# A change to a kernel

A Trainium2 kernel in Tile for eight cores. Each change is traced through the code before it is run; then its result is given, and at the end why.

## The inputs

From the reference program:

~~~python
kernel_name = 'mk_flamingo_gated_d1_seqx_r4_610644'
~~~

The reference program's inputs, by name, type and shape, before any split over the cores:

~~~text
x: bfloat16 [1, 2048, 256]
ctx_1024: bfloat16 [1, 1601, 256]
g_xattn: bfloat16 [1]
g_ffn: bfloat16 [1]
L0_xattn_Wq: bfloat16 [256, 32]
L0_xattn_bq: bfloat16 [32]
L0_xattn_Wk: bfloat16 [256, 32]
L0_xattn_bk: bfloat16 [32]
L0_xattn_Wv: bfloat16 [256, 32]
L0_xattn_bv: bfloat16 [32]
L0_xattn_Wo: bfloat16 [32, 256]
L0_xattn_bo: bfloat16 [256]
L0_ffn_router_w: bfloat16 [256, 8]
L0_ffn_router_b: bfloat16 [8]
L0_ffn_w1: bfloat16 [8, 256, 1024]
L0_ffn_b1: bfloat16 [8, 1024]
L0_ffn_w2: bfloat16 [8, 1024, 256]
L0_ffn_b2: bfloat16 [8, 256]
~~~

## The kernel

This version passes the check below.

~~~python
import concourse.bass as bass
import concourse.tile as tile
from concourse import mybir
from concourse.masks import make_identity
from concourse.kernels.custom_comms.mesh import tile_mesh_allgather_device, tile_mesh_alltoall_device
F32 = mybir.dt.float32
BF16 = mybir.dt.bfloat16
ACTF = mybir.ActivationFunctionType
ALU = mybir.AluOpType
AX = mybir.AxisListType
ENG = mybir.EngineType
S = 2048
SK = 1601
D = 256
NT = 13
E = 8
DFF = 1024
TOPK = 512
SCALE = 1.0 / (32.0 ** 0.5)
GROUPS = [list(range(8))]
NPASS = 5
LOCAL = 577
KW = [128, 128, 128, 128, 65, 128]
KWJ = [128, 128, 128, 128, 65] + [128] * 8
def input_shard_spec():
    return {"x": (None, ("core_a", "core_b", "hbm"), None)}
def kernel(tc, ins, outs):
    nc = tc.nc
    out = outs[0]
    ins = {k: v[:] for k, v in ins.items()}
    x = ins["x"][0]
    ctx = ins["ctx_1024"][0]
    with tc.sbuf_pool(name="const", bufs=1) as cp, \
            tc.sbuf_pool(name="work", bufs=2) as wp, \
            tc.manual_schedule(engines={ENG.PE, ENG.Activation, ENG.DVE, ENG.SP, ENG.Pool}):
        body(tc, nc, ins, out, x, ctx, cp, wp)
def body(tc, nc, ins, out, x, ctx, cp, wp):
    with tc.psum_pool(name="ps_h", bufs=2) as ps_h, \
            tc.psum_pool(name="ps_o", bufs=1) as ps_o, \
            tc.psum_pool(name="ps_m", bufs=1) as ps_m:
        x_sb = cp.tile([128, 2, D], BF16, name="x_sb")
        c_sb = cp.tile([128, 6, D], BF16, name="c_sb")
        wqkv = cp.tile([128, 3, 2, 32], BF16, name="wqkv")
        brow = cp.tile([1, 2, 32], BF16, name="brow")
        bvb = cp.tile([128, 32], BF16, name="bvb")
        wo = cp.tile([33, D], BF16, name="wo")
        gl = cp.tile([128, 2], BF16, name="gl")
        wr_b = cp.tile([128, 2, E], BF16, name="wr_b")
        rb_b = cp.tile([128, E], BF16, name="rb_b")
        b1n = cp.tile([64, 128], BF16, name="b1n")
        b2 = cp.tile([E, D], BF16, name="b2")
        warm = cp.tile([128, 1], F32, name="warm")
        dummy = cp.tile([128, 512], BF16, name="dummy")
        idb = cp.tile([128, 128], BF16, name="idb")
        make_identity(nc, idb[:])
        nc.gpsimd.dma_start(out=brow[:, 0], in_=ins["L0_xattn_bq"].unsqueeze(0))
        nc.gpsimd.dma_start(out=brow[:, 1], in_=ins["L0_xattn_bk"].unsqueeze(0))
        nc.vector.memset(warm[:], 0.0)
        nc.vector.memset(dummy[:], 0.0)
        wqa = cp.tile([128, 2, 2, 4, 32], BF16, name="wqa")
        nc.vector.memset(wqa[:], 0.0)
        rows = cp.tile([1, 6, 4, 32], BF16, name="rows")
        nc.vector.memset(rows[:], 0.0)
        for hh in range(4):
            nc.vector.memset(rows[:, hh, :, 1 + 4 * hh:5 + 4 * hh], 1.0)
        nc.vector.memset(rows[:, 5, :, 0:1], 1.0)
        ones = cp.tile([128, 128], BF16, name="ones")
        nc.vector.memset(ones[:], 1.0)
        va = cp.tile([128, 5, 8, 5], BF16, name="va")
        nc.vector.memset(va[:], 1.0)
        kvo = cp.tile([128, 168], BF16, name="kvo")
        nc.vector.memset(kvo[:, 128:168], 1.0)
        kvg = cp.tile([128, 8, 168], BF16, name="kvg")
        nc.scalar.dma_start(out=wqkv[:, 0], in_=ins["L0_xattn_Wq"].rearrange("(k p) c -> p k c", p=128))
        nc.scalar.dma_start(out=wqkv[:, 1], in_=ins["L0_xattn_Wk"].rearrange("(k p) c -> p k c", p=128))
        nc.scalar.activation(warm[:], warm[:], ACTF.Exp)
        nc.sync.dma_start(out=x_sb[:, 0], in_=x[0:128])
        nc.sync.dma_start(out=c_sb[:, 0:4], in_=ctx[0:512].rearrange("(t p) d -> p t d", p=128))
        nc.scalar.dma_start(out=wqkv[:, 2], in_=ins["L0_xattn_Wv"].rearrange("(k p) c -> p k c", p=128))
        nc.scalar.dma_start(out=bvb[:], in_=ins["L0_xattn_bv"].partition_broadcast(128))
        pid = nc.sync.partition_id()
        nc.sync.dma_start(out=c_sb[:, 5], in_=ctx[bass.ds(pid * 128 + LOCAL, 128)])
        nc.sync.dma_start(out=c_sb[0:65, 4], in_=ctx[512:LOCAL])
        nc.sync.dma_start(out=x_sb[:, 1], in_=x[128:256])
        w1 = [cp.tile([128, 2, DFF], BF16, name=f"w1_{e}") for e in range(E)]
        w2 = [cp.tile([128, 8, D], BF16, name=f"w2_{e}") for e in range(E)]
        def load_w1(e):
            nc.sync.dma_start(out=w1[e][:], in_=ins["L0_ffn_w1"][e].rearrange("(k p) f -> p k f", p=128))
        nc.sync.dma_start(out=b1n[:], in_=ins["L0_ffn_b1"].rearrange("e (f p) -> (e f) p", p=128))
        nc.sync.dma_start(out=wo[0:32], in_=ins["L0_xattn_Wo"])
        nc.sync.dma_start(out=wo[32:33], in_=ins["L0_xattn_bo"].unsqueeze(0))
        nc.sync.dma_start(out=gl[:, 0:1], in_=ins["g_xattn"].partition_broadcast(128))
        load_w1(0)
        nc.sync.dma_start(out=gl[:, 1:2], in_=ins["g_ffn"].partition_broadcast(128))
        nc.sync.dma_start(out=wr_b[:], in_=ins["L0_ffn_router_w"].rearrange("(k p) e -> p k e", p=128))
        nc.sync.dma_start(out=rb_b[:], in_=ins["L0_ffn_router_b"].partition_broadcast(128))
        nc.sync.dma_start(out=b2[:], in_=ins["L0_ffn_b2"])
        for e in range(1, E):
            load_w1(e)
        for e in range(E):
            nc.sync.dma_start(out=w2[e][:], in_=ins["L0_ffn_w2"][e].rearrange("(f p) d -> p f d", p=128))
        mhalf = cp.tile([128, 1], F32, name="mhalf")
        nc.gpsimd.memset(mhalf[:], -0.5)
        idf = cp.tile([128, 128], F32, name="idf")
        iot = cp.tile([128, NPASS, 32], F32, name="iot")
        io0 = cp.tile([128, 32], F32, name="io0")
        ots = [cp.tile([33, 128], BF16, name=f"ot{t}") for t in range(2)]
        def late_constants():
            make_identity(nc, idf[:])
            nc.gpsimd.iota(io0[:], [[1, 32]], base=0, channel_multiplier=0, allow_small_or_imprecise_dtypes=True)
            for i in range(NPASS):
                st = 32.0 ** -(i + 1)
                nc.gpsimd.tensor_scalar(iot[:, i], io0[:], st, -sum(32.0 ** -(k + 1) for k in range(i)), ALU.mult, ALU.add)
            for t in range(2):
                nc.gpsimd.memset(ots[t][32:33], 1.0)
        def stats(src):
            st = wp.tile([128, 6], F32, name="st", tag="st")
            mv = wp.tile([128, 2], F32, name="mv", tag="mv")
            nc.vector.bn_stats(st[:], src)
            nc.vector.bn_aggr(mv[:], st[:])
            rs = wp.tile([128, 1], F32, name="rs", tag="rs")
            ve = wp.tile([128, 1], F32, name="ve", tag="ve")
            nc.vector.tensor_scalar(ve[:], mv[:, 1:2], 1e-5, None, ALU.add)
            nc.gpsimd.tensor_tensor(rs[:], ve[:], mhalf[:], ALU.pow)
            return mv, rs
        cols = cp.tile([128, 6], F32, name="cols")
        xnt = cp.tile([128, 2, 2, 128], BF16, name="xnt")
        qbd = [cp.tile([128, 4, 128], BF16, name=f"qbd{t}") for t in range(2)]
        def qnorm(t):
            mv, rs = stats(x_sb[:, t])
            xn = wp.tile([128, D], BF16, name="xn", tag="xn")
            nc.vector.tensor_scalar(xn[:], x_sb[:, t], mv[:, 0:1], rs[:, 0:1], ALU.subtract, ALU.mult)
            return xn
        def qtr(t, xn):
            pxt = ps_m.tile([128, 2, 128], BF16, name="pxt", tag="m")
            for k in range(2):
                nc.tensor.transpose(pxt[:, k], xn[:, k * 128:(k + 1) * 128], idb[:])
            nc.vector.tensor_copy(xnt[:, t], pxt[:])
        def qproj(t):
            pq = ps_m.tile([128, 128], F32, name="pq", tag="m")
            for k in range(2):
                nc.tensor.matmul(pq[:], lhsT=wqa[:, 0, k].rearrange("p g r -> p (g r)"), rhs=xnt[:, t, k], start=k == 0, stop=k == 1)
            nc.vector.scalar_tensor_tensor(
                qbd[t][:], pq[:].unsqueeze(1).to_broadcast([128, 4, 128]), cols[:, 4:5],
                cols[:, 0:4].unsqueeze(2).to_broadcast([128, 4, 128]), ALU.add, ALU.mult)
        ct = cp.tile([128, 2, 6, 128], BF16, name="ct")
        kt = cp.tile([128, LOCAL], BF16, name="kt")
        ctf = ct[:].rearrange("p k t q -> p k (t q)")
        def kv_tr(pool, tag, js, act=False):
            n = len(js)
            w = sum(KW[j] for j in js)
            ptr = pool.tile([128, 2, n * 128], BF16, name="ptr", tag=tag)
            for i, j in enumerate(js):
                for k in range(2):
                    nc.tensor.transpose(ptr[:, k, i * 128:i * 128 + KW[j]], c_sb[0:KW[j], j, k * 128:(k + 1) * 128], idb[0:KW[j], 0:KW[j]])
            o = js[0] * 128
            if act:
                nc.vector.tensor_copy(ctf[:, 0, o:o + w], ptr[:, 0, 0:w])
                nc.scalar.copy(ctf[:, 1, o:o + w], ptr[:, 1, 0:w])
            else:
                nc.vector.tensor_copy(ctf[:, :, o:o + w], ptr[:, :, 0:w])
        def kv_k(pool, tag, js, dst, act=False):
            w = sum(KW[j] for j in js)
            o = js[0] * 128
            pk = pool.tile([128, w], F32, name="pk", tag=tag)
            for k in range(2):
                nc.tensor.matmul(pk[:], lhsT=wqa[:, 1, k].rearrange("p g r -> p (g r)"), rhs=ctf[:, k, o:o + w], start=k == 0, stop=k == 1)
            if act:
                nc.scalar.activation(dst, pk[:], ACTF.Identity, bias=cols[:, 5:6])
            else:
                nc.vector.tensor_scalar(dst, pk[:], cols[:, 5:6], None, ALU.add)
        def kv_v(pool, tag, js, dst):
            n = len(js)
            w = KW[js[0]]
            pv = pool.tile([128, n, 32], F32, name="pv", tag=tag)
            for i, j in enumerate(js):
                for k in range(2):
                    nc.tensor.matmul(pv[0:w, i], lhsT=ct[:, k, j, 0:w], rhs=wqkv[:, 2, k], start=k == 0, stop=k == 1)
            nc.vector.tensor_tensor(
                dst, pv[0:w, 0:n].rearrange("p t (h d) -> p t h d", h=8),
                bvb[0:w].rearrange("p (h d) -> p h d", h=8).unsqueeze(1).to_broadcast([w, n, 8, 4]), ALU.add)
        def ktile(j):
            return kt[:, j * 128:j * 128 + KWJ[j]] if j < 5 else kvg[:, j - 5, 0:128]
        def vtile(j, h):
            return va[0:KWJ[j], j, h] if j < 5 else kvg[:, j - 5, 128 + 5 * h:133 + 5 * h]
        x1 = cp.tile([128, 2, D], F32, name="x1")
        p_all = cp.tile([128, 2, E], F32, name="p_all")
        xtb = cp.tile([128, 2, 2, 128], BF16, name="xtb")
        tg = cp.tile([128, 2], F32, name="tg")
        wr = cp.tile([128, 2, E], F32, name="wr")
        rb = cp.tile([128, E], F32, name="rb")
        b1c = cp.tile([128, 64], F32, name="b1c")
        def scores(ps_s, t, j):
            w = KWJ[j]
            s = ps_s.tile([128, 2, 512], F32, name="s", tag="s")
            for half in range(2):
                g = 32 * (2 * (j % 2) + half)
                nc.tensor.matmul(s[0:w, half], lhsT=ktile(j)[g:g + 17],
                                 rhs=qbd[t][g:g + 17].rearrange("p h q -> p (h q)"), start=True, stop=True)
            ex = wp.tile([128, 8, 128], BF16, name="ex", tag="ex", bufs=3)
            nc.scalar.activation(ex[0:w].rearrange("p h q -> p (h q)"), s[0:w].rearrange("p a b -> p (a b)"), ACTF.Exp, scale=SCALE)
            return ex
        def av(o, ex, j):
            w = KWJ[j]
            for h in range(8):
                nc.tensor.matmul(o[:, h], lhsT=ex[0:w, h], rhs=vtile(j, h), start=(j == 0 and h == 0),
                                 stop=(j == NT - 1 and h == 7), skip_group_check=True)
        def post(t, o):
            r = wp.tile([128, 8], F32, name="r", tag="r")
            nc.vector.reciprocal(r[:], o[:, :, 4])
            on = wp.tile([128, 8, 4], BF16, name="on", tag="on")
            nc.vector.tensor_tensor(on[:], o[:, :, 0:4], r[:].unsqueeze(2).to_broadcast([128, 8, 4]), ALU.mult)
            yield
            pt = ps_m.tile([32, 128], BF16, name="pt", tag="m")
            nc.tensor.transpose(pt[:], on[:].rearrange("p h d -> p (h d)"), idb[:])
            nc.vector.tensor_copy(ots[t][0:32], pt[:])
            yield
            pp = ps_m.tile([128, D], F32, name="pp", tag="m")
            nc.tensor.matmul(pp[:], lhsT=ots[t][:], rhs=wo[:], start=True, stop=True)
            nc.vector.scalar_tensor_tensor(x1[:, t], pp[:], tg[:, 0:1], x_sb[:, t], ALU.mult, ALU.add)
            mv, rs = stats(x1[:, t])
            x2 = wp.tile([128, D], F32, name="x2", tag="x2")
            nc.vector.tensor_scalar(x2[:], x1[:, t], mv[:, 0:1], rs[:, 0:1], ALU.subtract, ALU.mult)
            yield
            px = ps_m.tile([128, 2, 128], F32, name="px", tag="m")
            for k in range(2):
                nc.tensor.transpose(px[:, k], x2[:, k * 128:(k + 1) * 128], idf[:])
            xtf = wp.tile([128, 2, 128], F32, name="xtf", tag="xtf")
            nc.vector.tensor_copy(xtb[:, t], px[:])
            nc.vector.tensor_copy(xtf[:], px[:])
            yield
            pl = ps_m.tile([128, E], F32, name="pl", tag="m")
            for k in range(2):
                nc.tensor.matmul(pl[:], lhsT=xtf[:, k], rhs=wr[:, k], start=k == 0, stop=k == 1)
            lg = wp.tile([128, E], F32, name="lg", tag="lg")
            nc.vector.tensor_tensor(lg[:], pl[:], rb[:], ALU.add)
            nm = wp.tile([128, 1], F32, name="nm", tag="nm")
            nc.vector.tensor_reduce(nm[:], lg[:], AX.X, ALU.max, negate=True)
            ss = wp.tile([128, 1], F32, name="ss", tag="ss")
            nc.scalar.activation(lg[:], lg[:], ACTF.Exp, bias=nm[:], accum_out=ss[:])
            rr = wp.tile([128, 1], F32, name="rr", tag="rr")
            nc.vector.reciprocal(rr[:], ss[:])
            nc.vector.tensor_scalar(p_all[:, t], lg[:], rr[:], None, ALU.mult)
        h1 = {}
        todo1 = [(t, g) for t in range(2) for g in range(16)]
        cnt = [0]
        def bank(name):
            cnt[0] += 1
            if ps_y is None or cnt[0] % 3 == 0:
                return ps_h.tile([128, 512], F32, name=name, tag="h")
            return ps_y.tile([128, 512], F32, name=name, tag="y")
        ps_y = None
        def mm1(eng, hbank=False):
            if not todo1:
                return
            t, g = todo1.pop(0)
            e, fq = divmod(g, 2)
            if fq == 0:
                h1[t, e] = cp.tile([128, 8, 128], BF16, name=f"h1_{t}_{e}")
            ht = h1[t, e]
            ph = (ps_h.tile([128, 512], F32, name="ph", tag="h") if hbank else bank("ph"))[:].rearrange("p (a b) -> p a b", a=4)
            for i in range(4):
                f = fq * 4 + i
                for k in range(2):
                    nc.tensor.matmul(ph[:, i], lhsT=w1[e][:, k, f * 128:(f + 1) * 128], rhs=xtb[:, t, k], start=k == 0, stop=k == 1)
            b = b1c[:, g * 4:g * 4 + 4]
            if eng == "v":
                hu = wp.tile([128, 4, 128], BF16, name="hu", tag="hu", bufs=2)
                nc.vector.tensor_tensor(hu[:], ph, b[:].unsqueeze(2).to_broadcast([128, 4, 128]), ALU.add)
                nc.vector.tensor_scalar(ht[:, fq * 4:fq * 4 + 4], hu[:], 0.0, None, ALU.max)
            else:
                for i in range(4):
                    nc.scalar.activation(ht[:, fq * 4 + i], ph[:, i], ACTF.Relu, bias=b[:, i:i + 1])
        def wcopy(i):
            for par in range(2):
                nc.vector.tensor_copy(wqa[:, i, :, 2 * par:2 * par + 2, 1:17],
                                      wqkv[:, i].rearrange("p k (h c) -> p k h c", h=2))
        mv, rs = stats(x_sb[:, 0])
        wcopy(0)
        wcopy(1)
        xn0 = wp.tile([128, D], BF16, name="xn", tag="xn")
        nc.vector.tensor_scalar(xn0[:], x_sb[:, 0], mv[:, 0:1], rs[:, 0:1], ALU.subtract, ALU.mult)
        for i in range(2):
            for par in range(2):
                nc.vector.tensor_copy(rows[:, 4 + i, 2 * par:2 * par + 2, 1:17], brow[:, i].rearrange("o (h c) -> o h c", h=2))
        with tc.psum_pool(name="ps_s", bufs=2) as ps_s:
            pd = ps_s.tile([128, 512], F32, name="pd", tag="s")
            for i in range(7):
                nc.tensor.matmul(pd[:], lhsT=dummy[:, 0:128], rhs=dummy[:], start=True, stop=True)
            loc = list(range(4))
            kv_tr(ps_h, "h", loc, act=True)
            qtr(0, xn0)
            pcol = ps_o.tile([128, 6], F32, name="pcol", tag="o")
            for c in range(6):
                nc.tensor.matmul(pcol[:, c:c + 1], lhsT=rows[:, c].rearrange("o g r -> o (g r)"), rhs=ones[0:1, 0:1], start=True, stop=True)
            nc.vector.tensor_copy(cols[:], pcol[:])
            kv_k(ps_h, "h", loc, kt[:, 0:512], act=True)
            qproj(0)
            kv_tr(ps_s, "s", [5])
            kv_k(ps_h, "h", [5], kvo[:, 0:128])
            kv_v(ps_o, "o", [5], kvo[:, 128:168].rearrange("p (t h d) -> p t h d", t=1, h=8)[:, :, :, 0:4])
            tile_mesh_allgather_device(tc, kvg[:], kvo[:], "R p f -> S p R f", replica_groups=GROUPS)
            late_constants()
            o = {}
            exs = {}
            seq = [(t, j) for t in range(2) for j in range(NT)]
            exs[0] = scores(ps_s, 0, 0)
            kv_v(ps_m, "m", loc, va[:, 0:4, :, 0:4])
            pend = {}
            gen = None
            for n, (t, j) in enumerate(seq):
                if n + 1 < len(seq):
                    exs[n + 1] = scores(ps_s, *seq[n + 1])
                if j == 0:
                    o[t] = ps_o.tile([128, 8, 5], F32, name="o", tag="o")
                av(o[t], exs.pop(n), j)
                if n == 0:
                    kv_tr(ps_h, "h", [4])
                if n == 1:
                    kv_k(ps_h, "h", [4], kt[:, 512:LOCAL])
                    kv_v(ps_m, "m", [4], va[0:65, 4:5, :, 0:4])
                    xn1 = qnorm(1)
                if n == 5:
                    qtr(1, xn1)
                if n == 6:
                    qproj(1)
                if n == 8:
                    nc.vector.tensor_copy(wr[:], wr_b[:])
                    nc.vector.tensor_copy(rb[:], rb_b[:])
                    pb1 = ps_m.tile([128, 64], BF16, name="pb1", tag="m")
                    nc.tensor.transpose(pb1[:], b1n[:], idb[0:64, 0:64])
                    nc.vector.tensor_copy(b1c[:], pb1[:])
                if n == 9:
                    nc.scalar.activation(tg[:], gl[:], ACTF.Tanh)
                if n == 12:
                    gen = post(0, o[0])
                    next(gen)
                if n in (13, 14, 17, 18):
                    next(gen, None)
                if n >= 18:
                    mm1("v")
            for k, _ in enumerate(post(1, o[1])):
                mm1("a")
                if k == 2:
                    mm1("a")
            ev = cp.tile([128, 8, 2], F32, name="ev")
            tile_mesh_alltoall_device(tc, ev[:], p_all[:], "R p t S -> S p R t", replica_groups=GROUPS)
        gt = cp.tile([128, 2, E], F32, name="gt")
        y = cp.tile([128, 2, D], BF16, name="y")
        with tc.psum_pool(name="ps_y", bufs=4, reuse_waits="tile") as ps_y:
            def mm2(t, e):
                py = (ps_y.tile([128, 512], F32, name="py", tag="y") if t == 0 else bank("py"))[:].rearrange("p (a b) -> p a b", a=2)
                for i in range(2):
                    for f in range(8):
                        nc.tensor.matmul(py[:, i], lhsT=h1[t, e + i][:, f], rhs=w2[e + i][:, f], start=f == 0, stop=f == 7)
                return py
            def gate(t, e, py):
                for i in range(2):
                    nc.vector.scalar_tensor_tensor(x1[:, t] if e + i < 7 else y[:, t], py[:, i], gt[:, t, e + i:e + i + 1], x1[:, t], ALU.mult, ALU.add)
            pys = []
            lo = cp.tile([128, NPASS + 1], F32, name="lo")
            nc.vector.memset(lo[:, 0:1], 0.0)
            for i in range(6):
                mm1("av"[i % 2])
            for i in range(NPASS):
                thr = wp.tile([128, 32], F32, name="thr", tag="thr")
                nc.vector.tensor_scalar(thr[:], iot[:, i], lo[:, i:i + 1], None, ALU.add)
                cm = wp.tile([128, 32, 16], BF16, name="cm", tag="cm")
                nc.vector.tensor_tensor(cm[:], ev[:].rearrange("p a b -> p (a b)").unsqueeze(1).to_broadcast([128, 32, 16]),
                                        thr[:].unsqueeze(2).to_broadcast([128, 32, 16]), ALU.is_ge)
                cn = wp.tile([128, 32], BF16, name="cn", tag="cn")
                with nc.allow_low_precision("counts up to 16 are exact in bf16"):
                    nc.vector.tensor_reduce(cn[:], cm[:], AX.X, ALU.add)
                pc = ps_o.tile([128, 32], F32, name="pc", tag="o")
                for eng in "ava":
                    if len(todo1) > 4:
                        mm1(eng)
                nc.tensor.matmul(pc[:], lhsT=ones[:], rhs=cn[:], start=True, stop=True)
                ok = wp.tile([128, 32], F32, name="ok", tag="ok")
                nk = wp.tile([128, 1], F32, name="nk", tag="nk")
                nc.vector.tensor_scalar(ok[:], pc[:], float(TOPK) - 0.5, None, ALU.is_ge, ALU.add, accum_out=nk[:])
                nc.vector.scalar_tensor_tensor(lo[:, i + 1:i + 2], nk[:], 32.0 ** -(i + 1), lo[:, i:i + 1], ALU.mult, ALU.add)
            mine = cp.tile([128, 1], F32, name="mine")
            nc.vector.tensor_scalar(mine[:], lo[:, NPASS:NPASS + 1], -sum(32.0 ** -(k + 1) for k in range(NPASS)), None, ALU.add)
            tha = cp.tile([128, 8, 1], F32, name="tha")
            tile_mesh_allgather_device(tc, tha[:], mine[:], "R p f -> S p R f", replica_groups=GROUPS)
            for i in range(4):
                pys.append(mm2(0, 2 * i))
                mm1("av"[i % 2], hbank=True)
            while todo1:
                mm1("a", hbank=True)
            nc.vector.tensor_tensor(gt[:], p_all[:], tha[:].rearrange("p a b -> p (b a)").unsqueeze(1).to_broadcast([128, 2, E]), ALU.is_ge)
            nc.vector.scalar_tensor_tensor(gt[:], gt[:], tg[:, 1:2], p_all[:], ALU.mult, ALU.mult)
            def bias2(t):
                pg = ps_m.tile([E, 128], F32, name="pg", tag="m")
                nc.tensor.transpose(pg[:], gt[:, t], idf[:])
                gtt = wp.tile([E, 128], BF16, name="gtt", tag="gtt")
                nc.vector.tensor_copy(gtt[:], pg[:])
                pb = ps_m.tile([128, D], F32, name="pb", tag="m")
                nc.tensor.matmul(pb[:], lhsT=gtt[:], rhs=b2[:], start=True, stop=True)
                nc.vector.tensor_tensor(x1[:, t], x1[:, t], pb[:], ALU.add)
            ya = cp.tile([128, 2, 8, D], BF16, name="ya")
            def send(t):
                tile_mesh_allgather_device(tc, ya[:, t], y[:, t], "R p d -> S p R d", replica_groups=GROUPS)
                nc.sync.dma_start(out=out[0].rearrange("(r t p) d -> t p r d", p=128, t=2)[t], in_=ya[:, t])
            for i, e in enumerate(range(0, E, 2)):
                if i == 0:
                    bias2(0)
                gate(0, e, pys[i])
            send(0)
            for i, e in enumerate(range(0, E, 2)):
                py = mm2(1, e)
                if i == 0:
                    bias2(1)
                gate(1, e, py)
            send(1)
~~~

## The check

Each version is built for the chip and then run in the instruction-level simulator with its race detector on. The run must end, and the outputs must be finite and agree with the reference within bounds. A version can fail by a data race, a semaphore race, a deadlock, NaN or inf, wrong values, a read of memory that it has not written, or a refusal by the build. The simulator fills memory that was never written with NaN and refuses most reads of bytes that still belong to an earlier tile. Tile gives a tile its slot at its first write; tiles of one tag take their slots in the order in which the code first writes them, while other ready work may be reordered; a deadlock over slots is found when the kernel is built.

## Change 1, to the kernel above

~~~diff
--- before.py
+++ after.py
@@ -143,9 +143,9 @@
             nc.vector.scalar_tensor_tensor(
                 qbd[t][:], pq[:].unsqueeze(1).to_broadcast([128, 4, 128]), cols[:, 4:5],
                 cols[:, 0:4].unsqueeze(2).to_broadcast([128, 4, 128]), ALU.add, ALU.mult)
-        ct = cp.tile([128, 2, 6, 128], BF16, name="ct")
+        ct = [cp.tile([128, 6, 128], BF16, name=f"ct{k}") for k in range(2)]
         kt = cp.tile([128, LOCAL], BF16, name="kt")
-        ctf = ct[:].rearrange("p k t q -> p k (t q)")
+        ctf = [c[:].rearrange("p t q -> p (t q)") for c in ct]
         def kv_tr(pool, tag, js, act=False):
             n = len(js)
             w = sum(KW[j] for j in js)
@@ -155,16 +155,17 @@
                     nc.tensor.transpose(ptr[:, k, i * 128:i * 128 + KW[j]], c_sb[0:KW[j], j, k * 128:(k + 1) * 128], idb[0:KW[j], 0:KW[j]])
             o = js[0] * 128
             if act:
-                nc.vector.tensor_copy(ctf[:, 0, o:o + w], ptr[:, 0, 0:w])
-                nc.scalar.copy(ctf[:, 1, o:o + w], ptr[:, 1, 0:w])
+                nc.vector.tensor_copy(ctf[0][:, o:o + w], ptr[:, 0, 0:w])
+                nc.scalar.copy(ctf[1][:, o:o + w], ptr[:, 1, 0:w])
             else:
-                nc.vector.tensor_copy(ctf[:, :, o:o + w], ptr[:, :, 0:w])
+                for k in range(2):
+                    nc.vector.tensor_copy(ctf[k][:, o:o + w], ptr[:, k, 0:w])
         def kv_k(pool, tag, js, dst, act=False):
             w = sum(KW[j] for j in js)
             o = js[0] * 128
             pk = pool.tile([128, w], F32, name="pk", tag=tag)
             for k in range(2):
-                nc.tensor.matmul(pk[:], lhsT=wqa[:, 1, k].rearrange("p g r -> p (g r)"), rhs=ctf[:, k, o:o + w], start=k == 0, stop=k == 1)
+                nc.tensor.matmul(pk[:], lhsT=wqa[:, 1, k].rearrange("p g r -> p (g r)"), rhs=ctf[k][:, o:o + w], start=k == 0, stop=k == 1)
             if act:
                 nc.scalar.activation(dst, pk[:], ACTF.Identity, bias=cols[:, 5:6])
             else:
@@ -175,7 +176,7 @@
             pv = pool.tile([128, n, 32], F32, name="pv", tag=tag)
             for i, j in enumerate(js):
                 for k in range(2):
-                    nc.tensor.matmul(pv[0:w, i], lhsT=ct[:, k, j, 0:w], rhs=wqkv[:, 2, k], start=k == 0, stop=k == 1)
+                    nc.tensor.matmul(pv[0:w, i], lhsT=ct[k][:, j, 0:w], rhs=wqkv[:, 2, k], start=k == 0, stop=k == 1)
             nc.vector.tensor_tensor(
                 dst, pv[0:w, 0:n].rearrange("p t (h d) -> p t h d", h=8),
                 bvb[0:w].rearrange("p (h d) -> p h d", h=8).unsqueeze(1).to_broadcast([w, n, 8, 4]), ALU.add)
@@ -246,7 +247,7 @@
         cnt = [0]
         def bank(name):
             cnt[0] += 1
-            if ps_y is None or cnt[0] % 3 == 0:
+            if ps_y is None or cnt[0] % 3:
                 return ps_h.tile([128, 512], F32, name=name, tag="h")
             return ps_y.tile([128, 512], F32, name=name, tag="y")
         ps_y = None
@@ -294,23 +295,22 @@
             for c in range(6):
                 nc.tensor.matmul(pcol[:, c:c + 1], lhsT=rows[:, c].rearrange("o g r -> o (g r)"), rhs=ones[0:1, 0:1], start=True, stop=True)
             nc.vector.tensor_copy(cols[:], pcol[:])
-            kv_k(ps_h, "h", loc, kt[:, 0:512], act=True)
             qproj(0)
-            kv_tr(ps_s, "s", [5])
+            kv_tr(ps_h, "h", [5])
+            kv_k(ps_s, "s", loc, kt[:, 0:512], act=True)
             kv_k(ps_h, "h", [5], kvo[:, 0:128])
+            seq = [(t, j) for t in range(2) for j in range(NT)]
+            exs = {0: scores(ps_s, 0, 0), 1: scores(ps_s, 0, 1)}
             kv_v(ps_o, "o", [5], kvo[:, 128:168].rearrange("p (t h d) -> p t h d", t=1, h=8)[:, :, :, 0:4])
             tile_mesh_allgather_device(tc, kvg[:], kvo[:], "R p f -> S p R f", replica_groups=GROUPS)
             late_constants()
             o = {}
-            exs = {}
-            seq = [(t, j) for t in range(2) for j in range(NT)]
-            exs[0] = scores(ps_s, 0, 0)
             kv_v(ps_m, "m", loc, va[:, 0:4, :, 0:4])
             pend = {}
             gen = None
             for n, (t, j) in enumerate(seq):
-                if n + 1 < len(seq):
-                    exs[n + 1] = scores(ps_s, *seq[n + 1])
+                if n + 2 < len(seq):
+                    exs[n + 2] = scores(ps_s, *seq[n + 2])
                 if j == 0:
                     o[t] = ps_o.tile([128, 8, 5], F32, name="o", tag="o")
                 av(o[t], exs.pop(n), j)
@@ -339,12 +339,7 @@
                     next(gen, None)
                 if n >= 18:
                     mm1("v")
-            for k, _ in enumerate(post(1, o[1])):
-                mm1("a")
-                if k == 2:
-                    mm1("a")
-            ev = cp.tile([128, 8, 2], F32, name="ev")
-            tile_mesh_alltoall_device(tc, ev[:], p_all[:], "R p t S -> S p R t", replica_groups=GROUPS)
+                    mm1("v")
         gt = cp.tile([128, 2, E], F32, name="gt")
         y = cp.tile([128, 2, D], BF16, name="y")
         with tc.psum_pool(name="ps_y", bufs=4, reuse_waits="tile") as ps_y:
@@ -358,10 +353,17 @@
                 for i in range(2):
                     nc.vector.scalar_tensor_tensor(x1[:, t] if e + i < 7 else y[:, t], py[:, i], gt[:, t, e + i:e + i + 1], x1[:, t], ALU.mult, ALU.add)
             pys = []
+            for k, _ in enumerate(post(1, o[1])):
+                if k < 3:
+                    pys.append(mm2(0, 2 * k))
+            ev = cp.tile([128, 8, 2], F32, name="ev")
+            tile_mesh_alltoall_device(tc, ev[:], p_all[:], "R p t S -> S p R t", replica_groups=GROUPS)
             lo = cp.tile([128, NPASS + 1], F32, name="lo")
             nc.vector.memset(lo[:, 0:1], 0.0)
-            for i in range(6):
-                mm1("av"[i % 2])
+            mm1("a")
+            mm1("v")
+            mm1("a")
+            mm1("v")
             for i in range(NPASS):
                 thr = wp.tile([128, 32], F32, name="thr", tag="thr")
                 nc.vector.tensor_scalar(thr[:], iot[:, i], lo[:, i:i + 1], None, ALU.add)
@@ -372,9 +374,11 @@
                 with nc.allow_low_precision("counts up to 16 are exact in bf16"):
                     nc.vector.tensor_reduce(cn[:], cm[:], AX.X, ALU.add)
                 pc = ps_o.tile([128, 32], F32, name="pc", tag="o")
-                for eng in "ava":
-                    if len(todo1) > 4:
-                        mm1(eng)
+                if i < 4:
+                    mm1("a")
+                    mm1("a")
+                if i == 4:
+                    pys.append(mm2(0, 6))
                 nc.tensor.matmul(pc[:], lhsT=ones[:], rhs=cn[:], start=True, stop=True)
                 ok = wp.tile([128, 32], F32, name="ok", tag="ok")
                 nk = wp.tile([128, 1], F32, name="nk", tag="nk")
@@ -384,9 +388,6 @@
             nc.vector.tensor_scalar(mine[:], lo[:, NPASS:NPASS + 1], -sum(32.0 ** -(k + 1) for k in range(NPASS)), None, ALU.add)
             tha = cp.tile([128, 8, 1], F32, name="tha")
             tile_mesh_allgather_device(tc, tha[:], mine[:], "R p f -> S p R f", replica_groups=GROUPS)
-            for i in range(4):
-                pys.append(mm2(0, 2 * i))
-                mm1("av"[i % 2], hbank=True)
             while todo1:
                 mm1("a", hbank=True)
             nc.vector.tensor_tensor(gt[:], p_all[:], tha[:].rearrange("p a b -> p (b a)").unsqueeze(1).to_broadcast([128, 2, E]), ALU.is_ge)
~~~

### Trace

1. The hunks in order.
- `ct`: one `[128, 2, 6, 128]` tile becomes two `[128, 6, 128]` tiles; `ctf` becomes a list.
- `kv_tr`, `kv_k`, `kv_v`: index the list; the non-act copy becomes two DVE copies.
- `bank`: test inverted to `cnt[0] % 3`, so tag "y" is taken only on multiples of 3.
- Prologue: `kv_tr([5])` moves to tag "h", the local `kv_k` to tag "s" after `qproj(0)`; two `scores` go ahead of the gather.
- Loop: scores lookahead 2, tags "s" and "ex".
- `n >= 18`: two `mm1("v")`; `post(1)` and the alltoall leave this scope.
- ps_y scope: `post(1)` with three `mm2`, then the alltoall, then four `mm1`.
- Search passes: two `mm1("a")` for i<4, `mm2(0, 6)` at i=4; the later block of four `mm2`/`mm1` is removed.

2. `ct` split. Bytes per partition stay at 2 × 6 × 128 × 2 = 3072. For js=[5], o=640 and w=128, ending at 768, the width of each flat view. For js=[4], o=512 and w=65, the source being `ptr[:, k, 0:w]`. Local: DVE writes `ctf[0][:, 0:512]`, ACT writes `ctf[1][:, 0:512]`, before `kv_k` and `kv_v` read them. Both engines may read PSUM. All three users index the list, so no stale form of `ct` is left.

3. Prologue banks. `s` is `[128, 2, 512]` F32, 4096 bytes, two banks; ps_s has 2 slots, four banks. With ps_h 2, ps_o 1 and ps_m 1, the total is 8. Tag "s" writes: `pd`, local `pk`, scores 0, scores 1. `pd` has no reader, so its slot frees after its matmuls; `pk` frees after the ACT Identity. Tag "h": `ptr` local, `ptr` [5], `pk` [5]; the third waits for the copies out of the first, emitted well before. Does the moved local `kv_k` still precede its readers? It writes `kt[:, 0:512]` before `scores(ps_s, 0, 0)` and `(0, 1)`; `qproj(0)` has written `qbd[0]`, and `cols` is written before both. Yes.

4. `kv_v([5])` now follows two scores on PE. Those need exp slots 0 and 1 only, nothing from the gather. `kvo[:, 0:128]` and `kvo[:, 128:168]` are both written before the gather call. The body of the gather helper is not printed; its arguments are unchanged.

5. Lookahead 2. Is `ex` with `bufs=3` enough?
- n=0: scores(2) takes the third `ex` slot and waits for exp(0) to free a "s" slot; exp(0) depends on nothing later.
- n=1: scores(3) needs the `ex` slot of index 0, last read by `av(0)`, emitted at n=0 before it.
- n=11: scores(13) needs the slot of index 10, freed by `av(10)`.
- n=23 issues scores(25); n=24 and 25 issue none, and the last pop finds index 25.
At most three `ex` tiles are live, and each reuse waits on an earlier `av`.

6. Reads that move earlier. Index 4 is scored at n=2; `kt[:, 512:LOCAL]` is written at n=1. Index 5 is scored at n=3, after the gather emitted before the loop. Index 13 uses `qbd[1]` at n=11; `qproj(1)` is at n=6. `va` tiles are read by `av` at its old trip, so they keep their order. All are written first.

7. The mm1 count. n=18..25 is 8 trips of two, giving 16: exactly the `(0, g)` entries. `xtb[:, 0]` is written in the `post(0)` segment run at n=17, so the mm1 at n=18 reads written data; `b1c` comes from n=8. `ps_y` is still None, so all use "h", and DVE drains each. `cnt` ends at 16 and all of `h1[0, 0..7]` exists. Then 4 gives 20, four passes of two give 28, and the `while todo1` loop does the last 4: 32. Nothing is missed.

8. `post(1)` now runs after ps_s closes. It uses ps_m and `o[1]` in ps_o, both still open. It yields four times, k=0..3; k<3 appends `mm2(0, 0)`, `mm2(0, 2)`, `mm2(0, 4)`, whose `h1[0, 0..5]` are complete. `xtb[:, 1]` is written before the fourth yield, ahead of the first t=1 `mm1`. ps_y lies over ps_s banks; Tile generates the waits at that reuse, now met by an `mm2` first.

9. Suspicion: can the "y" tag deadlock? Three of its four slots are held by `pys[0..2]` until `gate`, which needs `gt`, hence `tha`, hence every `pc` matmul. Calls of `bank` in this span: cnt 17 h, 18 y, 19 h, 20 h, 21 y, 22 h, 23 h, 24 y, 25 h, 26 h, 27 y, 28 h. So the fourth "y" tile is cnt 18, drained by DVE; cnt 21 is the fifth. Under a strict rotation it would want the slot of `pys[0]`, and PE would stop before `pc`: a cycle. Under allocation from a pool of free slots it takes the slot of cnt 18, whose readers are already emitted. Tile allocates slots from a free pool, with a release per tile depending on that tile's own accessors. So 18, 21, 24, 27 and then `mm2(0, 6)` reuse one slot in succession, each waiting for a DVE or ACT drain that depends on nothing later.

10. Had the old test `cnt[0] % 3 == 0` stayed, two of three calls would take "y"; the inverted test cuts them to one in three, and one slot still serves them. At i=4 `mm2(0, 6)` takes that slot after cnt 27's ACT Relu. From there all four slots are held, and the remaining four `mm1` pass `hbank=True`, so they use "h" only and ACT drains them.

11. Gates: `pys` holds e = 0, 2, 4, 6 in order, matching `pys[i]`. For t=1, `mm2` calls `bank` with cnt 29 h, 30 y, 31 h, 32 h; the one "y" needs a gate of t=0, emitted before. `h1[1, e]` is complete after the while loop.

12. Alltoall: `p_all[:, 1]` is written in the final segment of `post(1)`, before the call, and `p_all[:, 0]` at n=18. `ev` is a new tile read first in the pass loop. `pc` in ps_o follows `o[1]`, whose last reader is in the first segment of `post(1)`. Within a `py` bank group i=0 ends before i=1 starts, so clearing of has_written bits, which the Trainium skill's PSUM page says covers the whole bank, loses no open sum.

13. Weighing. No read precedes its write, counts are exact, and legality is unchanged. The riskiest new access is the cnt 21 write into tag "y" while three tiles are held; it closes because the one slot not held by `pys` has been drained. The residual risk is a deadlock if slots went by strict rotation. The forecast is that this version passes.

Verdict before the run: it passes the check (chance of passing: 77 in 100).

### Result

The version passed the check.

## Why change 1 passed

A near version read memory that it had not written, or went out of bounds:

~~~text
concourse.bass_interp.WorkerFailure: Worker process crashed during simulation: 1 (exit code 1), 2 (exit code 1), 3 (exit code 1), 4 (exit code 1), 5 (exit code 1), 6 (exit code 1), 7 (exit code 1), 8 (exit code 1)
Worker 1 raised RuntimeError: Attempt to read data for sbuf tensor xtb_217 (id: 57) accessed memory that's uninitialized
(The other workers' errors are in this exception's `raised`, and on stderr.)
~~~

From that version to this one:

~~~diff
--- before.py
+++ after.py
@@ -248,5 +248,5 @@
         def bank(name):
             cnt[0] += 1
-            if ps_y is None or cnt[0] % 3 == 0:
+            if ps_y is None or cnt[0] % 3:
                 return ps_h.tile([128, 512], F32, name=name, tag="h")
             return ps_y.tile([128, 512], F32, name=name, tag="y")
@@ -355,11 +355,12 @@
             pys = []
             for k, _ in enumerate(post(1, o[1])):
-                mm1("a")
-                if k in (1, 2):
-                    mm1("a")
+                if k < 3:
+                    pys.append(mm2(0, 2 * k))
             ev = cp.tile([128, 8, 2], F32, name="ev")
             tile_mesh_alltoall_device(tc, ev[:], p_all[:], "R p t S -> S p R t", replica_groups=GROUPS)
             lo = cp.tile([128, NPASS + 1], F32, name="lo")
             nc.vector.memset(lo[:, 0:1], 0.0)
+            mm1("a")
+            mm1("v")
             mm1("a")
             mm1("v")
@@ -374,8 +375,9 @@
                     nc.vector.tensor_reduce(cn[:], cm[:], AX.X, ALU.add)
                 pc = ps_o.tile([128, 32], F32, name="pc", tag="o")
-                mm1("a", hbank=True)
                 if i < 4:
-                    pys.append(mm2(0, 2 * i))
-                mm1("a", hbank=True)
+                    mm1("a")
+                    mm1("a")
+                if i == 4:
+                    pys.append(mm2(0, 6))
                 nc.tensor.matmul(pc[:], lhsT=ones[:], rhs=cn[:], start=True, stop=True)
                 ok = wp.tile([128, 32], F32, name="ok", tag="ok")
~~~

The place that the near version broke is the handover from the first token tile's `mm1` work to the second's. Two `mm1("v")` per trip for n = 18 to 25 use up all sixteen (0, g) entries, so the next `mm1` is entry (1, 0) and reads `xtb[:, 1]`. That half is written only by `nc.vector.tensor_copy(xtb[:, t], px[:])` in the fourth segment of `post(1, o[1])`, before the yield seen as k = 3.

The near version called `mm1("a")` in the body of that loop from k = 0, after segment one. Its matmul was thus emitted three segments ahead of the write. Tile orders accesses by the order in which they are traced, so no write stood before this read for it to wait on. The message names `xtb_217` as uninitialized, which fits. It does not name the reading instruction; that this is the k = 0 matmul is likely.

Here the loop body holds `if k < 3:` with `pys.append(mm2(0, 2 * k))`, which reads `h1[0, 0]` to `h1[0, 5]`, all complete. The first t = 1 `mm1` comes after the loop ends. The rule, from the code and the message: the write must be traced before the read.

On a chip. No chip run of this version is shown, and a pass in the simulator leaves that open.

The trace in hindsight. The deciding steps are 7 and 8: sixteen entries are used by n = 25, and `xtb[:, 1]` is "written before the fourth yield, ahead of the first t=1 `mm1`". That is the very order the near version broke.



Step 13 ranked the slots of tag "y" as the riskiest place, while the neighbouring failure was the `xtb` read. Step 9's doubt about strict rotation is settled by the pass: the build found no slot cycle. Step 4 rested on the gather helper, whose body is not printed; the run found no fault there.

To carry over. When a work list is drained faster and its next entries belong to a second tile, count which entry each call pops, and check that the generator segment writing that entry's input has already been run.
